# A change to a kernel

A Trainium2 kernel in raw Bass. Each change is traced through the code before it is run; then its result is given, and at the end why.

## The inputs

From the reference program:

~~~python
kernel_name = 'mk_xattn_ffn_d4_seqx_r8_e3e9dd'
~~~

The reference program's inputs, by name, type and shape:

~~~text
x: float32 [8, 256, 128]
ctx_1024: float32 [8, 256, 128]
fside_1x1xSxS2_0: float32 [1, 1, 256, 256]
mask_1x1xSxS2_ik0: int32 [1, 1, 256, 256]
mask_1x1xSxS2_fk0: float32 [1, 1, 256, 256]
mask_1x1xSxS2_ik1: int32 [1, 1, 256, 256]
L0_xattn_wq_w: float32 [128, 128]
L0_xattn_wq_b: float32 [128]
L0_xattn_wk_w: float32 [128, 128]
L0_xattn_wk_b: float32 [128]
L0_xattn_wv_w: float32 [128, 128]
L0_xattn_wv_b: float32 [128]
L0_xattn_out_w: float32 [128, 128]
L0_xattn_out_b: float32 [128]
L0_ffn_gate_w: float32 [128, 8]
L0_ffn_Wg: float32 [8, 128, 256]
L0_ffn_Wu: float32 [8, 128, 256]
L0_ffn_Wd: float32 [8, 256, 128]
L1_xattn_wq: float32 [128, 16, 8]
L1_xattn_wk: float32 [128, 16, 8]
L1_xattn_wv: float32 [128, 16, 8]
L1_xattn_wo: float32 [16, 8, 128]
L1_ffn_w_ln1: float32 [128]
L1_ffn_Wq: float32 [128, 1024]
L1_ffn_Wkva: float32 [128, 48]
L1_ffn_Wkvb: float32 [16, 512]
L1_ffn_Wo: float32 [1024, 128]
L1_ffn_w_ln2: float32 [128]
L1_ffn_Wgate: float32 [128, 8]
L1_ffn_expert_bias: float32 [8]
L1_ffn_Wg: float32 [8, 128, 64]
L1_ffn_Wu: float32 [8, 128, 64]
L1_ffn_Wd: float32 [8, 64, 128]
L1_ffn_sWg: float32 [1, 128, 64]
L1_ffn_sWu: float32 [1, 128, 64]
L1_ffn_sWd: float32 [1, 64, 128]
L2_xattn_Wq: float32 [128, 128]
L2_xattn_bq: float32 [128]
L2_xattn_Wk: float32 [128, 128]
L2_xattn_bk: float32 [128]
L2_xattn_Wv: float32 [128, 128]
L2_xattn_bv: float32 [128]
L2_xattn_Wo: float32 [128, 128]
L2_xattn_bo: float32 [128]
L2_ffn_Wr: float32 [128, 16]
L2_ffn_br: float32 [16]
L2_ffn_W1: float32 [16, 128, 512]
L2_ffn_W3: float32 [16, 128, 512]
L2_ffn_W2: float32 [16, 512, 128]
L2_ffn_gamma: float32 [16, 128]
L2_ffn_beta: float32 [16, 128]
L3_xattn_wq_w: float32 [128, 128]
L3_xattn_wq_b: float32 [128]
L3_xattn_wk_w: float32 [128, 128]
L3_xattn_wk_b: float32 [128]
L3_xattn_wv_w: float32 [128, 128]
L3_xattn_wv_b: float32 [128]
L3_xattn_wo_w: float32 [128, 128]
L3_xattn_wo_b: float32 [128]
L3_ffn_w_gate: float32 [384, 128]
L3_ffn_w_up: float32 [384, 128]
L3_ffn_w_down: float32 [128, 384]
~~~

## The kernel

This version passes the check below. Parts that the changes do not touch are left out, as marked.

~~~python
from contextlib import ExitStack, nullcontext
import concourse.bass as bass
from concourse import mybir
P = 128
D = 128
B, S = 8, 256
NT = B * S // P
PAIR = 2 * S
NPAIR = B // 2
TP = PAIR // P
H, HD = 16, 8
G = 4
HG = H // G
VW = HD + 1
EPS = 1e-5
# ... lines 16 to 23 left out
N_CHOSEN = 512 // 8 * 2
class Parts:
    pass
N_CONST = 4
ATTN_SEMS = """ln_partial ln_stats ln_msq pool_vare rstd_ready xn_ready xn_turned xnt_ready ctx_copied k_projected q_projected
# ... lines 29 to 35 stand in the diff
    SC, PT, PV, MI = c.SC, c.PT, c.PV, c.MI
    scale = 1.0 if kind == "alibi" else HD ** -0.5
    DUOS = H
    PER_B = DUOS // 2
    VD = 32 if mla else HD
    SLOT = 64 if mla else 32
    OT_H = P // SLOT
# ... lines 43 to 49 stand in the diff
        T_BLOCKS = ((0, 0), (0, 1), (1, 0), (1, 1))
    KEYS = (P, S) if mla else (S, S)
    def ot_of_step(st):
        u = st - 2
# ... lines 54 to 75 stand in the diff
        s = stage_sems(nc, scope, name, ATTN_SEMS)
        scope.callback(clear_sems, nc, s)
# ... lines 78 to 93 stand in the diff
        A.pt = sb("pt", [P, 2, 2, 4, P])
        A.ot = sb("ot", [P, S])
        A.rec = sb("rec", [P, 2, OT_H])
        A.attn = sb("attn", [P, 2, 2, H * VD])
        A.attnt = sb("attnt", [P, NA, P])
        A.m01 = sb("m01", [P, 2, S]) if kind in ("alibi", "mul") else None
        A.alibi = sb("alibi", [P, 2, S], BF16) if kind == "alibi" else None
        A.maskt_f = sb("maskt_f", [P, 2, S]) if kind == "alibi" else None
        A.open_k = sb("open_k", [P, S]) if kind == "alibi" else None
        A.open_q = sb("open_q", [P, 2, S]) if kind == "alibi" else None
        A.ctx = None if mla else sb("ctx", [P, PAIR])
# ... lines 105 to 111 stand in the diff
            nc.gpsimd.memset(A.v[:, :, :, :], 1.0).then_inc(s["qbd_zeroed"], 1)
            nc.gpsimd.memset(A.qbd[:, :, :], 0.0).then_inc(s["qbd_zeroed"], 1)
# ... lines 114 to 135 stand in the diff
                            rows = slice(64 * i, 64 * i + 64)
                            ins_ = nc.gpsimd.tensor_tensor(A.qbd[rows, 2 * t + i, :], A.rot[rows, t % 2, 0, :],
                                                           A.rot[rows, t % 2, 1, :], ALU.add)
                        ins_.then_inc(s["q_ready"], 1)
        @block.tensor
        def _(pe):
            pe.wait_ge(W.loaded, W.n_loaded)
            if kind == "alibi":
# ... lines 144 to 184 stand in the diff
                                pe.wait_ge(s["v_ready"], n * TP + t)
                            nc.tensor.matmul(PV[:, :], A.latent[:, t * P:(t + 1) * P], W.wvb[:, :], start=True, stop=True)\
                                .then_inc(s["v_projected"], 1)
                    pe.wait_ge(s["rope_rotated"], (n + 1) * 2)
                    for t in range(PER_B):
                        if t >= 2:
                            pe.wait_ge(s["k_ready"], n * PER_B + t - 1)
                        nc.tensor.matmul(PT[:, t % 2, :], W.wkb[:, t, :], A.latent[:, :], start=True, stop=True)\
                            .then_inc(s["k_projected"], 1)
                    pe.wait_ge(s["q_ready"], n * PER_B + PER_B)
                    pe.wait_ge(s["k_ready"], n * PER_B + PER_B)
# ... lines 196 to 201 stand in the diff
                        h, bank = hh + i, u % 2 * 2 + i
                        for qt in range(2):
                            q0 = b * S + qt * P
                            out = SC[:, bank, qt * S:qt * S + KEYS[qt]]
                            ins_ = nc.tensor.matmul(out, A.qbd[:, h, q0:q0 + P],
                                                    A.kt[:, h // 2 if mla else h // HG, b * S:b * S + KEYS[qt]],
                                                    start=True, stop=kind != "alibi")
                            if kind == "alibi":
                                ins_ = nc.tensor.matmul(out, c.slope_ident[:, h, :], A.alibi[:, qt, :], start=False, stop=True)
                    ins_.then_inc(s["scores_ready"], 1)
# ... lines 212 to 229 stand in the diff
                            h = hh + i
                            r0 = SLOT * (h % OT_H)
                            q0 = P if mla and kt == 1 else 0
                            src = A.pt[:, u % 2, i, 2 * kt:2 * kt + (S - q0) // P, :].rearrange("p b q -> p (b q)")
# ... lines 234 to 252 stand in the diff
                        ins_ = nc.tensor.matmul(MI[:, 0:D], A.attnt[:, a, :], W.wo[:, a, :], start=a == 0, stop=mla and a == NA - 1)
# ... lines 254 to 278 stand in the diff
            if kind in ("alibi", "mul"):
                nc.vector.tensor_scalar(A.m01[:, :, :], W.mask_i[:, :, :], 0.0, None, ALU.not_equal).then_inc(s["setup"], 1)
            if kind == "alibi":
                nc.vector.tensor_scalar(A.maskt_f[:, :, :], W.maskt_i[:, :, :], 0.0, None, ALU.not_equal).then_inc(s["setup"], 1)
                dve.wait_ge(s["setup"], 2)
                nc.vector.tensor_tensor(W.bias[:, :, :], W.bias[:, :, :], A.m01[:, :, :], ALU.mult).then_inc(s["setup"], 1)
                nc.vector.tensor_tensor(A.open_k[:, :], A.maskt_f[:, 0, :], A.maskt_f[:, 1, :], ALU.add).then_inc(s["setup"], 1)
                nc.vector.tensor_scalar(A.m01[:, :, :], A.m01[:, :, :], 1.0, BIG, ALU.subtract, ALU.mult).then_inc(s["setup"], 1)
                dve.wait_ge(s["setup"], 5)
                nc.vector.tensor_tensor(A.alibi[:, :, :], W.bias[:, :, :], A.m01[:, :, :], ALU.add).then_inc(s["setup"], 1)
                dve.wait_ge(s["open_counted"], 1)
                for b in range(2):
                    nc.vector.tensor_scalar(A.open_q[:, b, :], MI[:, 0:S], 0.0, None, ALU.is_gt).then_inc(s["setup"], 1)
# ... lines 292 to 333 stand in the diff
                            dst, src = A.qbd[rows, g * HG + j, :], SC[rows, g, :]
                            if kind == "alibi":
                                ins_ = nc.vector.scalar_tensor_tensor(dst, src, W.bq[rows, g:g + 1],
                                                                      A.open_q[rows, :, :].rearrange("p b s -> p (b s)"),
                                                                      ALU.add, ALU.mult)
                            else:
                                ins_ = nc.vector.tensor_scalar(dst, src, W.bq[rows, g:g + 1], scale, ALU.add, ALU.mult)
                        ins_.then_inc(s["q_ready"], 1)
                def rotate():
                    dve.wait_ge(s["rope_projected"], n + 1)
                    for k in range(2):
                        nc.vector.tensor_tensor(A.rot[:, 0, k, :], PT[:, k, :], W.rope_k[:, k, :], ALU.mult).then_inc(s["rope_rotated"], 1)
                    dve.wait_ge(s["rope_rotated"], (n + 1) * 2)
                    nc.vector.tensor_tensor(A.rope[:, :], A.rot[:, 0, 0, :], A.rot[:, 0, 1, :], ALU.add).then_inc(s["rope_ready"], 1)
                    dve.wait_ge(s["rope_ready"], n + 1)
                    for t in range(PER_B):
                        dve.wait_ge(s["q_projected"], n * PER_B + t + 1)
                        if t >= 2:
                            dve.wait_ge(s["q_ready"], n * PER_B + t - 1)
                        for k in range(2):
                            nc.vector.tensor_tensor(A.rot[:, t % 2, k, :], SC[:, t % 2 * 2 + k, :], W.rope_q[:, k, :], ALU.mult)\
                                .then_inc(s["q_rotated"], 1)
                    for t in range(PER_B):
                        dve.wait_ge(s["k_projected"], n * PER_B + t + 1)
                        nc.vector.tensor_tensor(A.kt[:, t, :], PT[:, t % 2, :], A.rope[:, :], ALU.add).then_inc(s["k_ready"], 1)
                def mask_and_max(u):
                    dve.wait_ge(s["scores_ready"], n * DUOS + u + 1)
# ... lines 361 to 364 left out
                    else:
                        if u >= 2:
                            dve.wait_ge(s["p_ready"], n * DUOS + u - 1)
# ... lines 368 to 374 left out
                                    ALU.mult if kind == "mul" else ALU.add, ALU.max, A.mx[:, u % 2, i, qt:qt + 1])
                        ins_.then_inc(s["masked"], 1)
                    dve.wait_ge(s["masked"], n * DUOS + u + 1)
                    if kind == "alibi" and u >= 2:
# ... lines 379 to 392 stand in the diff
                    nc.vector.reciprocal(A.rec[:, :, :], pv[:, :, :, VD]).then_inc(s["sum_inverted"], 1)
                    dve.wait_ge(s["sum_inverted"], n * OTS + o + 1)
                    for qt in range(2):
                        ins_ = nc.vector.tensor_tensor(
                            A.attn[:, b, qt, h0 * VD:(h0 + OT_H) * VD].rearrange("p (h w) -> p h w", h=OT_H),
                            pv[:, qt, :, 0:VD], A.rec[:, qt, :].unsqueeze(2).to_broadcast([P, OT_H, VD]), ALU.mult)
# ... lines 399 to 439 stand in the diff
                    if u >= 2:
                        act.wait_ge(s["p_turned"], (n * DUOS + u - 1) * 2)
                    for i in range(2):
                        for qt in range(2):
                            keys = KEYS[qt]
                            src = (SC[:, u % 2 * 2 + i, qt * S:qt * S + keys] if kind == "alibi"
# ... lines 446 to 461 stand in the diff
                    else:
                        for j in range(OT_H):
# ... lines 464 to 483 stand in the diff
    with nc.Block() as block:
        @block.gpsimd
        def _(pool):
            for one in s.values():
# ... lines 488 to 490 left out
def gate_tokens(nc, name, c, s, A, kind, src, w_gate, w_col, E, loaded, n_loaded, bias_row=None, keep_rows=None):
    N_IT = NT // TP
    with nc.Block() as block:
        @block.gpsimd
        def _(pool):
            with loop(pool, N_IT) as it:
                pool.wait_ge(s["stats"], it * TP + TP)
                pool.nop(nofuse=True)
                if kind == "rms":
                    nc.gpsimd.tensor_tensor(A.msq[:, :], A.mv[:, :, 0], A.mv[:, :, 0], ALU.mult).then_inc(s["msq"], 1)
                    pool.wait_ge(s["msq"], it + 1)
                    nc.gpsimd.tensor_tensor(A.vare[:, :], A.msq[:, :], A.mv[:, :, 1], ALU.add).then_inc(s["vare"], 1)
                    pool.wait_ge(s["vare"], it * 2 + 1)
                    pool.nop(nofuse=True)
                    nc.gpsimd.tensor_scalar(A.vare[:, :], A.vare[:, :], EPS, None, ALU.add).then_inc(s["vare"], 1)
                    pool.wait_ge(s["vare"], it * 2 + 2)
                else:
                    nc.gpsimd.tensor_scalar(A.vare[:, :], A.mv[:, :, 1], EPS, None, ALU.add).then_inc(s["vare"], 1)
                    pool.wait_ge(s["vare"], it + 1)
                nc.gpsimd.tensor_tensor(A.rstd[:, :], A.vare[:, :], c.mhalf[:, 0:TP], ALU.pow).then_inc(s["rstd"], 1)
# ... lines 511 to 580 left out
def choose_tokens(nc, c, s, A, E):
    CAP = N_CHOSEN
    ROWS = B * E
    MI, PT = c.MI, c.PT
# ... lines 585 to 665 left out
def run_experts(nc, name, c, s, A, n_exp, unroll, IT, src, dst, subs=1, ln=None):
    CH = NT // TP
    UNITS = unroll * CH
    SC, PT = c.SC, c.PT
    n_it = n_exp // unroll
    with nc.Block() as block:
# ... lines 672 to 681 left out
        def _(pe):
            pe.sem_inc(s["down"], 2 * CH)
            with loop(pe, n_it) as it:
                def gate_up(t):
# ... lines 686 to 688 left out
                    for i in range(IT):
                        k = it * (UNITS * IT) + (t * IT + i)
                        pe.wait_ge(s["h_ready"], k + 1)
                        bank = 2 * ((t * IT + i) % 2)
# ... lines 693 to 695 left out
                def down(t):
# ... lines 697 to 699 left out
                    for tt in range(TP):
                        for sub in range(subs):
                            bank = sub if subs == 2 else t % 2
                            rows = slice(64 * sub, 64 * sub + 64) if subs == 2 else slice(0, P)
# ... lines 704 to 720 left out
        def _(dve):
            dve.sem_inc(s["h_ready"], 2)
            dve.sem_inc(s["added"], 2)
            with loop(dve, n_it) as it:
# ... lines 725 to 732 left out
                def add(t):
                    r, ch = t // CH, t % CH
                    dve.wait_ge(s["down"], it * UNITS + t + 1 + 2 * CH)
                    for tt in range(TP):
                        tile = ch * TP + tt
                        for sub in range(subs):
                            if subs == 2 and sub == 1:
                                dve.wait_ge(s["half_added"], it * (UNITS * TP) + t * TP + tt + 1)
                            bank = sub if subs == 2 else t % 2
# ... lines 742 to 756 left out
    A = Parts()
    A.st = sb(f"{name}_st", [P, TP, 6])
    A.mv = sb(f"{name}_mv", [P, TP, 2])
    A.msq = sb(f"{name}_msq", [P, TP])
    A.vare = sb(f"{name}_vare", [P, TP])
    A.rstd = sb(f"{name}_rstd", [P, TP])
    A.xn = sb(f"{name}_xn", [P, TP, D])
    A.xnt4 = sb(f"{name}_xnt4", [P, TP * P])
    A.logits = sb(f"{name}_logits", [P, NT, E])
    A.prob = sb(f"{name}_prob", [P, NT, E])
    A.r1 = sb(f"{name}_r1", [P, NT])
    A.r2 = sb(f"{name}_r2", [P, NT])
    A.gate = sb(f"{name}_gate", [P, NT, n_col])
    A.wg = sb(f"{name}_wg", [P, 2, IT, P])
    A.wu = sb(f"{name}_wu", [P, 2, IT, P])
    A.wd = sb(f"{name}_wd", [P, 2, IT, D])
    A.sg = sb(f"{name}_sg", [P, 2, PAIR])
    A.h = sb(f"{name}_h", [P, 2, IT, PAIR])
    return A
def expert_choice_ffn(nc, c, a, W):
    E = 8
    with ExitStack() as scope:
        def sb(name, shape, dt=F32):
            return scope.enter_context(nc.sbuf_tensor(name, shape, dt))
        A = moe_tiles(sb, "F0", E, E, 2)
        A.cols, A.rows = sb("F0_cols", [P, 2, B, E]), sb("F0_rows", [B * E, S])
        A.left, A.top8 = sb("F0_left", [B * E, S]), sb("F0_top8", [B * E, 8])
        c.xnt = sb("F0_xnt", [P, B * S])
# ... lines 785 to 789 left out
def shared_and_routed_ffn(nc, c, a, W):
    E, PAIRS = 8, 5
    with ExitStack() as scope:
        def sb(name, shape, dt=F32):
            return scope.enter_context(nc.sbuf_tensor(name, shape, dt))
        A = moe_tiles(sb, "F1", E, 2 * PAIRS, 1)
        A.hot1, A.hot2, A.rest = sb("F1_hot1", [P, NT, E]), sb("F1_hot2", [P, NT, E]), sb("F1_rest", [P, NT, E])
        A.r3, A.r4 = sb("F1_r3", [P, NT]), sb("F1_r4", [P, NT])
        s = stage_sems(nc, scope, "F1", GATE_SEMS + ROUTE_SEMS + EXPERT_SEMS)
        scope.callback(clear_sems, nc, s)
        c.xnt = sb("F1_xnt", [P, B * S])
# ... lines 801 to 814 left out
def place_rows(nc, c, s, A):
    PV, MI = c.PV, c.MI
# ... lines 817 to 886 left out
def run_routed_experts(nc, c, s, A, rows_dram, out_dram):
    SC, PT, PV, MI = c.SC, c.PT, c.PV, c.MI
# ... lines 889 to 895 left out
    with nc.Block() as block:
# ... lines 897 to 904 left out
        def _(pe):
            pe.sem_inc(s["xs_turned"], 2)
            pe.wait_ge(s["weights"], 16 * 5)
            with loop(pe, N_IT) as it:
# ... lines 909 to 927 left out
                def down(r):
                    pe.wait_ge(s["ht_ready"], j0 + r + 2)
                    pe.wait_ge(s["y_normed"], j0 + r + 1)
                    bank = PT[:, 1, 0:D] if r % 2 else PV[:, 0:D]
# ... lines 932 to 977 left out
        def _(dve):
            dve.sem_inc(s["h_ready"], 2)
            dve.sem_inc(s["y_normed"], 2)
            with loop(dve, N_IT) as it:
# ... lines 982 to 986 left out
                def moments(r):
                    bank = PT[:, 1, 0:D] if r % 2 else PV[:, 0:D]
# ... lines 989 to 994 left out
                def normalise(r):
                    bank = PT[:, 1, 0:D] if r % 2 else PV[:, 0:D]
                    dve.wait_ge(s["y_rstd"], j0 + r + 1)
                    nc.vector.tensor_scalar(A.yn[:, r % 2, :], bank, A.ymv[:, r % 2, 0:1], A.yrstd[:, r % 2:r % 2 + 1],
                                            ALU.subtract, ALU.mult).then_inc(s["y_normed"], 1)
# ... lines 1000 to 1048 left out
def routed_ffn(nc, c, a, W):
    rows_dram = nc.dram_tensor("routed_rows", (TILES * P, D), F32, kind="Internal").ap()
    out_dram = nc.dram_tensor("routed_out", (TILES * P, D), F32, kind="Internal").ap()
    with ExitStack() as scope:
        def sb(name, shape, dt=F32):
            return scope.enter_context(nc.sbuf_tensor(f"F2_{name}", shape, dt))
        s = stage_sems(nc, scope, "F2", GATE_SEMS + ROUTE_SEMS + PLACE_SEMS + ["xs_even", "xs_odd", "ys_even", "ys_odd"])
        scope.callback(clear_sems, nc, s)
        A = Parts()
        A.prob = sb("prob", [P, NT, E2])
        A.hot1 = sb("hot1", [P, NT, E2])
        A.hot2 = sb("hot2", [P, NT, E2])
        A.rest = sb("rest", [P, NT, E2])
        A.logits = sb("logits", [P, NT, E2])
        A.r1 = sb("r1", [P, NT])
        A.r2 = sb("r2", [P, NT])
        A.r3 = sb("r3", [P, NT])
        A.r4 = sb("r4", [P, NT])
        A.w1 = sb("weight1", [P, NT])
        A.w2 = sb("weight2", [P, NT])
        A.pos = sb("pos", [P, 2, NT], I32)
        A.expert = sb("expert", [P, TILES], I32)
        gw1, gw2 = A.w1, A.w2
        with ExitStack() as inner:
            def sbi(name, shape, dt=F32):
                return inner.enter_context(nc.sbuf_tensor(f"F2_{name}", shape, dt))
# ... lines 1075 to 1097 left out
            with ExitStack() as early:
                def sbe(name, shape, dt=F32):
                    return early.enter_context(nc.sbuf_tensor(f"F2_{name}", shape, dt))
# ... lines 1101 to 1105 left out
            with ExitStack() as early:
                def sbe(name, shape, dt=F32):
                    return early.enter_context(nc.sbuf_tensor(f"F2_{name}", shape, dt))
# ... lines 1109 to 1129 left out
def quantised_ffn(nc, c, a):
    SC, PT, PV, MI = c.SC, c.PT, c.PV, c.MI
    N = B * S
    XS, US, GS, GG, OS = range(5)
    with ExitStack() as scope:
        def sb(name, shape, dt=F32):
            return scope.enter_context(nc.sbuf_tensor(f"F3_{name}", shape, dt))
        s = stage_sems(nc, scope, "F3", QUANT_SEMS)
        scope.callback(clear_sems, nc, s)
        st, mv = sb("ln_stats", [P, NT, 6]), sb("ln_moments", [P, NT, 2])
        vare, rstd = sb("ln_variance", [P, NT]), sb("ln_rstd", [P, NT])
# ... lines 1141 to 1153 left out
            nc.gpsimd.tensor_tensor(rstd[:, :], vare[:, :], c.mhalf[:, 0:NT], ALU.pow).then_inc(s["rstd"], 1)
# ... lines 1155 to 1317 left out
def build(nc, a, out):
    with ExitStack() as top:
        def sb(name, shape, dt=F32):
            return top.enter_context(nc.sbuf_tensor(name, shape, dt))
        def sem(name):
            return top.enter_context(nc.semaphore(name))
        c = Parts()
        c.x = sb("x", [P, NT, D])
        c.ctx = sb("ctx_t", [P, B * S])
        c.ident = sb("ident", [P, P])
        c.mhalf = sb("mhalf", [P, NT])
# ... lines 1329 to 1334 left out
        c.xnt = None
        c.const_ready = sem("const_ready")
        c.SC = top.enter_context(nc.psum_tensor("SC", [P, 4, 512], F32))
        c.PT = top.enter_context(nc.psum_tensor("PT", [P, 2, 512], F32))
        c.PV = top.enter_context(nc.psum_tensor("PV", [P, 512], F32))
        c.MI = top.enter_context(nc.psum_tensor("MI", [P, 512], F32))
        x_loaded, out_stored, zeroed = sem("x_loaded"), sem("out_stored"), sem("zeroed")
        W = []
# ... lines 1343 to 1363 left out
        F1.w_ln = sb("F1_w_ln", [P, 1])
        F1.bias = sb("F1_bias", [1, 8])
# ... lines 1366 to 1369 left out
        F2w.bias = sb("F2_bias", [1, E2])
# ... lines 1371 to 1373 left out
        def sbm(name, shape, dt=F32):
            return latent_scope.enter_context(nc.sbuf_tensor(name, shape, dt))
        M = Parts()
        M.wq = sbm("M_wq", [P, 8, P])
# ... lines 1378 to 1380 left out
        M.wlat = sbm("M_wlat", [P, P])
# ... lines 1382 to 1386 left out
        M.bias = sbm("M_bias", [P, 2, S])
        M.w_ln = sbm("M_w_ln", [P, 1])
# ... lines 1389 to 1446 left out
def lay_out(i):
# ... lines 1448 to 1466 left out
    for l, (wq, wk, wv, wo, bq, bk, bv, bo) in enumerate(layers):
# ... lines 1468 to 1501 left out
    wq, wkva, wkvb = i["L1_ffn_Wq"], i["L1_ffn_Wkva"], i["L1_ffn_Wkvb"]
# ... lines 1503 to 1544 left out
~~~

## The check

Each version is built for the chip and then run in the instruction-level simulator with its race detector on. The run must end, and the outputs must be finite and agree with the reference within bounds. A version can fail by a data race, a semaphore race, a deadlock, NaN or inf, wrong values, a read of memory that it has not written, or a refusal by the build. The simulator fills memory that was never written with NaN and refuses most reads of bytes that still belong to an earlier tile.

## Change 1, to the kernel above

~~~diff
--- before.py
+++ after.py
@@ -29,7 +29,7 @@
     k_ready q_ready v_projected v_ready scores_ready masked max_ready p_ready p_turned pt_low_ready pt_high_ready
     values_weighed ot_ready ot_turned mi_read sum_inverted attn_ready attn_turned attnt_ready out_projected x_updated setup
     qbd_zeroed open_counted h_partial h_stats latent_projected latent_ready rope_projected rope_rotated rope_ready
-    q_rotated""".split()
+    q_rotated q_odd_ready bq_scaled""".split()
 def attention(nc, c, W, name, kind):
     mla = kind == "mla"
     ident, ones_row = c.ident, c.ones_row
@@ -43,7 +43,8 @@
     OTS = 2 * H // OT_H
     VM = VD + 1 if mla else SLOT
     NA = H * VD // P
-    JOBS = 1 + OTS + 4 * 2
+    JOBS = OTS + 4 * 2
+    LATE = 5
     if mla:
         T_BLOCKS = ((0, 0), (0, 1), (1, 1))
     else:
@@ -54,22 +55,23 @@
         return u // (OT_H // 2) if 0 <= u < DUOS and (u + 1) % (OT_H // 2) == 0 else None
     def tail_of_step(st):
         for b in range(2):
-            if st - (PER_B * (b + 1) - 1) in (3, 4):
-                return b, st - (PER_B * (b + 1) - 1) - 3
+            qt = st - (PER_B * (b + 1) - 1) - (3 if mla else 4)
+            if qt in (0, 1):
+                return b, qt
         return None
     def mi_job(what, at):
-        n = 1
-        for st in range(DUOS + 4):
+        n = 0
+        for st in range(DUOS + LATE):
             if tail_of_step(st) is not None:
                 if (what, at) == ("turn_attn", tail_of_step(st)):
                     return n
                 n += 1
+            if tail_of_step(st) is not None:
+                if (what, at) == ("project", tail_of_step(st)):
+                    return n
+                n += 1
             if ot_of_step(st) is not None:
                 if (what, at) == ("turn_back", ot_of_step(st)):
-                    return n
-                n += 1
-            if tail_of_step(st) is not None:
-                if (what, at) == ("project", tail_of_step(st)):
                     return n
                 n += 1
     with ExitStack() as scope:
@@ -78,16 +80,17 @@
         def sb(nm, shape, dt=F32):
             return scope.enter_context(nc.sbuf_tensor(f"{name}_{nm}", shape, dt))
         A = Parts()
-        A.st = sb("st", [P, TP, 6])
-        A.mv = sb("mv", [P, TP, 2])
-        A.vare = sb("vare", [P, TP])
-        A.rstd = sb("rstd", [P, TP])
-        A.xn = sb("xn", [P, TP, D])
-        A.xnt = sb("xnt", [P, PAIR])
+        A.st = sb("st", [P, NT, 6])
+        A.mv = sb("mv", [P, NT, 2])
+        A.vare = sb("vare", [P, NT])
+        A.rstd = sb("rstd", [P, NT])
+        A.xnt = sb("xnt", [P, NPAIR, PAIR])
         A.qbd = sb("qbd", [P, H, PAIR])
         A.kt = sb("kt", [P, PER_B if mla else G, PAIR])
         A.v = sb("v", [P, TP, H, VM])
         A.y = sb("y", [P, 2, 2, 2, S]) if kind != "alibi" else None
+        def xn(tt):
+            return A.y[:, tt // 8, tt // 4 % 2, tt // 2 % 2, tt % 2 * D:(tt % 2 + 1) * D] if mla else c.h[:, tt, :]
         A.mx = sb("mx", [P, 2, 2, 2])
         A.nmx = sb("nmx", [P, 2, 2, 2])
         A.p = sb("p", [P, 2, 2, 2, S])
@@ -105,7 +108,8 @@
         A.latent = sb("latent", [P, PAIR]) if mla else None
         A.rot = sb("rot", [P, 2, 2, PAIR]) if mla else None
         A.rope = sb("rope", [P, PAIR]) if mla else None
-        A.msq = sb("msq", [P, TP]) if mla else None
+        A.msq = sb("msq", [P, NT]) if mla else None
+        A.bq_scaled = sb("bq_scaled", [P, G]) if kind in ("add", "mul") else None
         block = scope.enter_context(nc.Block())
         @block.gpsimd
         def _(pool):
@@ -114,22 +118,20 @@
             if mla:
                 nc.gpsimd.memset(A.ot[:, :], 0.0).then_inc(s["qbd_zeroed"], 1)
                 pool.wait_ge(s["qbd_zeroed"], 3)
-            with pool.Fori(0, NPAIR) as n:
-                pool.wait_ge(s["ln_stats"], n * TP + TP)
-                pool.nop(nofuse=True)
-                nc.gpsimd.tensor_scalar(A.vare[:, :], A.mv[:, :, 1], EPS, None, ALU.add).then_inc(s["pool_vare"], 1)
-                pool.wait_ge(s["pool_vare"], n * (3 if mla else 1) + 1)
-                nc.gpsimd.tensor_tensor(A.rstd[:, :], A.vare[:, :], c.mhalf[:, 0:TP], ALU.pow).then_inc(s["rstd_ready"], 1)
-                if mla:
-                    pool.wait_ge(s["h_stats"], n * TP + TP)
-                    nc.gpsimd.tensor_tensor(A.msq[:, :], A.mv[:, :, 0], A.mv[:, :, 0], ALU.mult).then_inc(s["ln_msq"], 1)
-                    pool.wait_ge(s["ln_msq"], n + 1)
-                    nc.gpsimd.tensor_tensor(A.vare[:, :], A.msq[:, :], A.mv[:, :, 1], ALU.add).then_inc(s["pool_vare"], 1)
-                    pool.wait_ge(s["pool_vare"], n * 3 + 2)
-                    pool.nop(nofuse=True)
-                    nc.gpsimd.tensor_scalar(A.vare[:, :], A.vare[:, :], EPS, None, ALU.add).then_inc(s["pool_vare"], 1)
-                    pool.wait_ge(s["pool_vare"], n * 3 + 3)
-                    nc.gpsimd.tensor_tensor(A.rstd[:, :], A.vare[:, :], c.mhalf[:, 0:TP], ALU.pow).then_inc(s["rstd_ready"], 1)
+            pool.wait_ge(s["ln_stats"], NT)
+            nc.gpsimd.tensor_scalar(A.vare[:, :], A.mv[:, :, 1], EPS, None, ALU.add).then_inc(s["pool_vare"], 1)
+            pool.wait_ge(s["pool_vare"], 1)
+            nc.gpsimd.tensor_tensor(A.rstd[:, :], A.vare[:, :], c.mhalf[:, :], ALU.pow).then_inc(s["rstd_ready"], 1)
+            if mla:
+                pool.wait_ge(s["h_stats"], NT)
+                nc.gpsimd.tensor_tensor(A.msq[:, :], A.mv[:, :, 0], A.mv[:, :, 0], ALU.mult).then_inc(s["ln_msq"], 1)
+                pool.wait_ge(s["ln_msq"], 1)
+                nc.gpsimd.tensor_tensor(A.vare[:, :], A.msq[:, :], A.mv[:, :, 1], ALU.add).then_inc(s["pool_vare"], 1)
+                pool.wait_ge(s["pool_vare"], 2)
+                nc.gpsimd.tensor_scalar(A.vare[:, :], A.vare[:, :], EPS, None, ALU.add).then_inc(s["pool_vare"], 1)
+                pool.wait_ge(s["pool_vare"], 3)
+                nc.gpsimd.tensor_tensor(A.rstd[:, :], A.vare[:, :], c.mhalf[:, :], ALU.pow).then_inc(s["rstd_ready"], 1)
+                with pool.Fori(0, NPAIR) as n:
                     for t in range(PER_B):
                         pool.wait_ge(s["q_rotated"], (n * PER_B + t + 1) * 2)
                         for i in range(2):
@@ -144,41 +146,52 @@
                 pe.wait_ge(c.const_ready, N_CONST)
                 pe.wait_ge(s["setup"], 6)
                 nc.tensor.matmul(MI[:, 0:S], c.ones_mat[:, :], A.open_k[:, :], start=True, stop=True).then_inc(s["open_counted"], 1)
-            with pe.Fori(0, NPAIR) as n:
-                pe.wait_ge(s["xn_ready"], n * TP + TP)
+            for m in range(NPAIR):
+                pe.wait_ge(s["xn_ready"], m * TP + TP)
                 for tt in range(TP):
-                    ins_ = nc.tensor.transpose(MI[:, tt * P:(tt + 1) * P], A.xn[:, tt, :], ident[:, :])
+                    ins_ = nc.tensor.transpose(SC[:, m, tt * P:(tt + 1) * P], xn(m * TP + tt), ident[:, :])
                 ins_.then_inc(s["xn_turned"], 1)
+            pe.wait_ge(s["xnt_ready"], NPAIR)
+            def attend(n, first=False, end=False):
+                xnt = None if end else A.xnt[:, 0, :] if first else A.xnt[:, bass.ds(n, 1), :].rearrange("p o t -> p (o t)")
                 def project_cross():
+                    for g in range(G):
+                        nc.tensor.matmul(SC[:, g, :], W.wq[:, g, :], xnt, start=True, stop=True).then_inc(s["q_projected"], 1)
                     pe.wait_ge(s["ctx_copied"], n + 1)
-                    for g, bank in enumerate((PT[:, 0, :], PT[:, 1, :], PV[:, :])):
+                    if not first:
+                        pe.wait_ge(s["pt_low_ready"], n * DUOS)
+                        pe.wait_ge(s["pt_high_ready"], n * DUOS)
+                    for g, bank in enumerate((PT[:, 0, :], PT[:, 1, :], SC[:, 0, :], SC[:, 1, :])):
+                        if g >= 2:
+                            pe.wait_ge((s["q_ready"], s["q_ready"] if kind == "alibi" else s["q_odd_ready"])[g - 2],
+                                       n * G + g - 1 if kind == "alibi" else n * 2 + 1)
                         nc.tensor.matmul(bank, W.wk[:, g, :], A.ctx[:, :], start=True, stop=True).then_inc(s["k_projected"], 1)
-                    pe.wait_ge(s["xnt_ready"], n + 1)
-                    for g in range(G):
-                        nc.tensor.matmul(SC[:, g, :], W.wq[:, g, :], A.xnt[:, :], start=True, stop=True).then_inc(s["q_projected"], 1)
-                    pe.wait_ge(s["k_ready"], n * G + 1)
-                    nc.tensor.matmul(PT[:, 0, :], W.wk[:, 3, :], A.ctx[:, :], start=True, stop=True).then_inc(s["k_projected"], 1)
-                    pe.wait_ge(s["k_ready"], n * G + 2)
+                    pe.wait_ge(s["q_ready"], n * G + 3 if kind == "alibi" else n * 2 + 2)
                     for tt in range(TP):
-                        out = PT[:, 1, tt * D:(tt + 1) * D]
+                        out = SC[:, 2, tt * D:(tt + 1) * D]
                         nc.tensor.matmul(out, A.ctx[:, tt * P:(tt + 1) * P], W.wv[:, :], start=True, stop=False)
                         ins_ = nc.tensor.matmul(out, ones_row[:, :], W.brow[:, 0, :], start=False, stop=True)
                     ins_.then_inc(s["v_projected"], 1)
-                    pe.wait_ge(s["q_ready"], n * G + G)
                     pe.wait_ge(s["k_ready"], n * G + G)
-                    pe.wait_ge(s["v_ready"], n + 1)
+                    if kind == "alibi":
+                        pe.wait_ge(s["q_ready"], n * G + G)
+                    else:
+                        pe.wait_ge(s["q_odd_ready"], n * 2 + 2)
                 def project_latent():
-                    pe.wait_ge(s["xnt_ready"], n + 1)
-                    nc.tensor.matmul(PV[:, :], W.wlat[:, :], A.xnt[:, :], start=True, stop=True).then_inc(s["latent_projected"], 1)
+                    if not first:
+                        pe.wait_ge(s["ot_ready"], n * OTS)
+                        pe.wait_ge(s["pt_low_ready"], n * DUOS)
+                        pe.wait_ge(s["pt_high_ready"], n * DUOS)
+                    nc.tensor.matmul(PV[:, :], W.wlat[:, :], xnt, start=True, stop=True).then_inc(s["latent_projected"], 1)
                     for k, w in enumerate((W.wkr, W.wks)):
-                        ins_ = nc.tensor.matmul(PT[:, k, :], w[:, :], A.xnt[:, :], start=True, stop=True)
+                        ins_ = nc.tensor.matmul(PT[:, k, :], w[:, :], xnt, start=True, stop=True)
                     ins_.then_inc(s["rope_projected"], 1)
                     pe.wait_ge(s["latent_ready"], n + 1)
                     for t in range(PER_B):
                         if t >= 2:
                             pe.wait_ge(s["q_rotated"], (n * PER_B + t - 1) * 2)
                         for k, w in enumerate((W.wq, W.wqs)):
-                            ins_ = nc.tensor.matmul(SC[:, t % 2 * 2 + k, :], w[:, t, :], A.xnt[:, :], start=True, stop=True)
+                            ins_ = nc.tensor.matmul(SC[:, t % 2 * 2 + k, :], w[:, t, :], xnt, start=True, stop=True)
                         ins_.then_inc(s["q_projected"], 1)
                         if t < TP:
                             if t >= 1:
@@ -196,6 +209,8 @@
                     pe.wait_ge(s["v_ready"], n * TP + TP)
                 def scores(u):
                     b, hh = u // PER_B, u % PER_B * 2
+                    if u == 1 and not mla:
+                        pe.wait_ge(s["v_ready"], n + 1)
                     if u >= 2:
                         pe.wait_ge(s["p_ready"] if kind == "alibi" else s["masked"], n * DUOS + u - 1)
                     for i in range(2):
@@ -212,18 +227,18 @@
                 def turn_probs(u):
                     pe.wait_ge(s["p_ready"], n * DUOS + u + 1)
                     for i, evac in ((0, s["pt_low_ready"]), (1, s["pt_high_ready"])):
-                        if u >= 1:
+                        if u >= 1 or not first:
                             pe.wait_ge(evac, n * DUOS + u)
                         for t, (kt, qt) in enumerate(T_BLOCKS):
                             ins_ = nc.tensor.transpose(PT[:, i, t * P:(t + 1) * P], A.p[:, u % 2, i, qt, kt * P:(kt + 1) * P],
                                                        ident[:, :])
                         ins_.then_inc(s["p_turned"], 1)
-                def weigh_values(u):
+                def weigh_values(u, n):
                     b, hh = u // PER_B, u % PER_B * 2
                     pe.wait_ge(s["pt_low_ready"], n * DUOS + u + 1)
                     pe.wait_ge(s["pt_high_ready"], n * DUOS + u + 1)
                     o = u // (OT_H // 2)
-                    if u % (OT_H // 2) == 0 and o >= 1:
+                    if u % (OT_H // 2) == 0 and (o >= 1 or not first):
                         pe.wait_ge(s["ot_ready"], n * OTS + o)
                     for kt in range(2):
                         for i in range(2):
@@ -234,19 +249,20 @@
                             ins_ = nc.tensor.matmul(PV[r0:r0 + VM, q0:S], A.v[:, 2 * b + kt, h, :], src,
                                                     start=kt == 0, stop=kt == 1)
                     ins_.then_inc(s["values_weighed"], 1)
-                def turn_back(o):
+                def turn_back(o, n):
                     pe.wait_ge(s["ot_ready"], n * OTS + o + 1)
-                    pe.wait_ge(s["mi_read"], n * JOBS + mi_job("turn_back", o))
+                    if mi_job("turn_back", o) or not first:
+                        pe.wait_ge(s["mi_read"], n * JOBS + mi_job("turn_back", o))
                     for qt in range(2):
                         ins_ = nc.tensor.transpose(MI[:, qt * P:(qt + 1) * P], A.ot[:, qt * P:(qt + 1) * P], ident[:, :])
                     ins_.then_inc(s["ot_turned"], 1)
-                def turn_attn(b, qt):
+                def turn_attn(b, qt, n):
                     pe.wait_ge(s["attn_ready"], n * OTS + OTS // 2 * (b + 1))
                     pe.wait_ge(s["mi_read"], n * JOBS + mi_job("turn_attn", (b, qt)))
                     for a in range(NA):
                         ins_ = nc.tensor.transpose(MI[:, a * P:(a + 1) * P], A.attn[:, b, qt, a * P:(a + 1) * P], ident[:, :])
                     ins_.then_inc(s["attn_turned"], 1)
-                def project_out(b, qt):
+                def project_out(b, qt, n):
                     pe.wait_ge(s["attnt_ready"], n * TP + b * 2 + qt + 1)
                     pe.wait_ge(s["mi_read"], n * JOBS + mi_job("project", (b, qt)))
                     for a in range(NA):
@@ -254,25 +270,35 @@
                     if not mla:
                         ins_ = nc.tensor.matmul(MI[:, 0:D], ones_row[:, :], W.brow[:, 1, :], start=False, stop=True)
                     ins_.then_inc(s["out_projected"], 1)
-                if mla:
-                    project_latent()
-                else:
-                    project_cross()
-                scores(0)
-                for st in range(DUOS + 4):
-                    tail, o = tail_of_step(st), ot_of_step(st)
-                    if tail is not None:
-                        turn_attn(*tail)
-                    if st + 1 < DUOS:
-                        scores(st + 1)
+                def step(st, n):
                     if st < DUOS:
                         turn_probs(st)
                     if 1 <= st <= DUOS:
-                        weigh_values(st - 1)
-                    if o is not None:
-                        turn_back(o)
-                    if tail is not None:
-                        project_out(*tail)
+                        weigh_values(st - 1, n)
+                    if tail_of_step(st) is not None:
+                        project_out(*tail_of_step(st), n)
+                    if ot_of_step(st) is not None:
+                        turn_back(ot_of_step(st), n)
+                if not first:
+                    step(DUOS, n - 1)
+                if not end:
+                    (project_latent if mla else project_cross)()
+                    scores(0)
+                for st in range(LATE if end else DUOS):
+                    late = st + DUOS + 1 if st < LATE and not first else 0
+                    if not end and st + 1 < DUOS:
+                        scores(st + 1)
+                    for at, m in ((late, n - 1), (0 if end else st, n)):
+                        if tail_of_step(at) is not None:
+                            turn_attn(*tail_of_step(at), m)
+                    if late:
+                        step(late, n - 1)
+                    if not end:
+                        step(st, n)
+            attend(0, first=True)
+            with pe.Fori(1, NPAIR) as n:
+                attend(n)
+            attend(NPAIR, end=True)
         @block.vector
         def _(dve):
             dve.wait_ge(W.loaded, W.n_loaded)
@@ -292,42 +318,37 @@
                 dve.wait_ge(s["setup"], 8)
             if kind == "mul":
                 dve.wait_ge(s["setup"], 1)
-            with dve.Fori(0, NPAIR) as n:
-                for tt in range(TP):
-                    nc.vector.bn_stats(A.st[:, tt, :], c.x[:, n * TP + tt, :]).then_inc(s["ln_partial"], 1)
-                dve.wait_ge(s["ln_partial"], n * TP + TP)
-                dve.nop(nofuse=True)
-                for tt in range(TP):
-                    nc.vector.bn_aggr(A.mv[:, tt, :], A.st[:, tt, :]).then_inc(s["ln_stats"], 1)
-                dve.wait_ge(s["ln_stats"], n * TP + TP)
-                dve.wait_ge(s["rstd_ready"], n * (2 if mla else 1) + 1)
-                for tt in range(TP):
-                    nc.vector.tensor_scalar(c.h[:, n * TP + tt, :] if mla else A.xn[:, tt, :], c.x[:, n * TP + tt, :],
-                                            A.mv[:, tt, 0:1], A.rstd[:, tt:tt + 1], ALU.subtract, ALU.mult)\
-                        .then_inc(s["h_partial"] if mla else s["xn_ready"], 1)
+            for tt in range(NT):
+                nc.vector.bn_stats(A.st[:, tt, :], c.x[:, tt, :]).then_inc(s["ln_partial"], 1)
+            dve.wait_ge(s["ln_partial"], NT)
+            for tt in range(NT):
+                nc.vector.bn_aggr(A.mv[:, tt, :], A.st[:, tt, :]).then_inc(s["ln_stats"], 1)
+            dve.wait_ge(s["ln_stats"], NT)
+            dve.wait_ge(s["rstd_ready"], 1)
+            for tt in range(NT):
+                nc.vector.tensor_scalar(c.h[:, tt, :], c.x[:, tt, :], A.mv[:, tt, 0:1], A.rstd[:, tt:tt + 1], ALU.subtract, ALU.mult)\
+                    .then_inc(s["h_partial" if mla else "xn_ready"], 1)
+            if mla:
+                dve.wait_ge(s["h_partial"], NT)
+                for tt in range(NT):
+                    nc.vector.bn_stats(A.st[:, tt, :], c.h[:, tt, :]).then_inc(s["h_partial"], 1)
+                dve.wait_ge(s["h_partial"], 2 * NT)
+                for tt in range(NT):
+                    nc.vector.bn_aggr(A.mv[:, tt, :], A.st[:, tt, :]).then_inc(s["h_stats"], 1)
+                dve.wait_ge(s["rstd_ready"], 2)
+                for tt in range(NT):
+                    nc.vector.tensor_scalar(xn(tt), c.h[:, tt, :], A.rstd[:, tt:tt + 1], None, ALU.mult)\
+                        .then_inc(s["xn_ready"], 1)
+            for m in range(NPAIR):
+                dve.wait_ge(s["xn_turned"], m + 1)
                 if mla:
-                    dve.wait_ge(s["h_partial"], n * (2 * TP) + TP)
-                    dve.nop(nofuse=True)
-                    for tt in range(TP):
-                        nc.vector.bn_stats(A.st[:, tt, :], c.h[:, n * TP + tt, :]).then_inc(s["h_partial"], 1)
-                    dve.wait_ge(s["h_partial"], n * (2 * TP) + 2 * TP)
-                    dve.nop(nofuse=True)
-                    for tt in range(TP):
-                        nc.vector.bn_aggr(A.mv[:, tt, :], A.st[:, tt, :]).then_inc(s["h_stats"], 1)
-                    dve.wait_ge(s["rstd_ready"], n * 2 + 2)
-                    for tt in range(TP):
-                        nc.vector.tensor_scalar(A.xn[:, tt, :], c.h[:, n * TP + tt, :], A.rstd[:, tt:tt + 1], None, ALU.mult)\
-                            .then_inc(s["xn_ready"], 1)
-                dve.wait_ge(s["xn_turned"], n + 1)
-                if mla:
-                    nc.vector.tensor_scalar(A.xnt[:, :], MI[:, :], W.w_ln[:, 0:1], None, ALU.mult).then_inc(s["xnt_ready"], 1)
+                    nc.vector.tensor_scalar(A.xnt[:, m, :], SC[:, m, :], W.w_ln[:, 0:1], None, ALU.mult).then_inc(s["xnt_ready"], 1)
                 else:
-                    nc.vector.tensor_copy(A.xnt[:, :], MI[:, :]).then_inc(s["xnt_ready"], 1)
-                dve.wait_ge(s["xnt_ready"], n + 1)
-                dve.sem_inc(s["mi_read"], 1)
+                    nc.vector.tensor_copy(A.xnt[:, m, :], SC[:, m, :]).then_inc(s["xnt_ready"], 1)
+            def attend(n, first=False, end=False):
                 def queries_cross():
                     dve.wait_ge(s["qbd_zeroed"], 2)
-                    for g in range(G):
+                    for g in range(0, G, 1 if kind == "alibi" else 2):
                         dve.wait_ge(s["q_projected"], n * G + g + 1)
                         for j in range(HG):
                             rows = slice(32 * j, 32 * j + 32)
@@ -379,14 +400,14 @@
                         dve.wait_ge(s["p_ready"], n * DUOS + u - 1)
                     nc.vector.tensor_scalar(A.nmx[:, u % 2, :, :], A.mx[:, u % 2, :, :], -1.0, None, ALU.mult)\
                         .then_inc(s["max_ready"], 1)
-                def copy_turned(u):
+                def copy_turned(u, n):
                     dve.wait_ge(s["p_turned"], (n * DUOS + u) * 2 + 1)
                     if u >= 2:
                         dve.wait_ge(s["values_weighed"], n * DUOS + u - 1)
                     nb = len(T_BLOCKS)
                     nc.vector.tensor_copy(A.pt[:, u % 2, 0, 0:nb, :], PT[:, 0, 0:nb * P].rearrange("p (a c) -> p a c", a=nb))\
                         .then_inc(s["pt_low_ready"], 1)
-                def normalise(o):
+                def normalise(o, n):
                     b, h0 = o // (OTS // 2), o % (OTS // 2) * OT_H
                     dve.wait_ge(s["ot_turned"], n * OTS + o + 1)
                     pv = MI[:, 0:2 * P].rearrange("p (q h w) -> p q h w", q=2, h=OT_H)
@@ -399,41 +420,66 @@
                     ins_.then_inc(s["attn_ready"], 1)
                     dve.wait_ge(s["attn_ready"], n * OTS + o + 1)
                     dve.sem_inc(s["mi_read"], 1)
-                def add_to_x(b, qt):
+                def add_to_x(b, qt, n):
                     dve.wait_ge(s["out_projected"], n * TP + b * 2 + qt + 1)
                     xt = (c.h if mla else c.x)[:, n * TP + (b * 2 + qt), :]
                     nc.vector.tensor_tensor(xt, xt, MI[:, 0:D], ALU.add).then_inc(s["mi_read"], 1)
-                if mla:
-                    rotate()
-                else:
-                    queries_cross()
-                for st in range(DUOS + 4):
-                    if st < DUOS:
+                def step(st, n):
+                    if 1 <= st <= DUOS:
+                        copy_turned(st - 1, n)
+                    if tail_of_step(st - 1) is not None:
+                        add_to_x(*tail_of_step(st - 1), n)
+                    if ot_of_step(st - 1) is not None:
+                        normalise(ot_of_step(st - 1), n)
+                if not first:
+                    step(DUOS, n - 1)
+                if not end:
+                    (rotate if mla else queries_cross)()
+                for st in range(LATE if end else DUOS):
+                    if not end:
                         mask_and_max(st)
-                    if 1 <= st <= DUOS:
-                        copy_turned(st - 1)
-                    if ot_of_step(st) is not None:
-                        normalise(ot_of_step(st))
-                    if tail_of_step(st) is not None:
-                        add_to_x(*tail_of_step(st))
+                    if st < LATE and not first:
+                        step(st + DUOS + 1, n - 1)
+                    if not end:
+                        step(st, n)
+            attend(0, first=True)
+            with dve.Fori(1, NPAIR) as n:
+                attend(n)
+            attend(NPAIR, end=True)
         @block.scalar
         def _(act):
             act.wait_ge(W.loaded, W.n_loaded)
             act.wait_ge(s["qbd_zeroed"], 3 if mla else 1)
-            with act.Fori(0, NPAIR) as n:
-                if mla:
+            if kind in ("add", "mul"):
+                nc.scalar.activation(A.bq_scaled[:, :], W.bq[:, :], ACT.Copy, scale=scale).then_inc(s["bq_scaled"], 1)
+                act.wait_ge(s["bq_scaled"], 1)
+                act.wait_ge(s["qbd_zeroed"], 2)
+            def attend(n, first=False, end=False):
+                def latents_and_values():
                     act.wait_ge(s["latent_projected"], n + 1)
                     nc.scalar.copy(A.latent[:, :], PV[:, :]).then_inc(s["latent_ready"], 1)
                     for tt in range(TP):
                         act.wait_ge(s["v_projected"], n * TP + tt + 1)
                         nc.scalar.copy(A.v[:, tt, :, 0:VD], PV[:, :].rearrange("p (h w) -> p h w", h=H)).then_inc(s["v_ready"], 1)
-                else:
-                    nc.scalar.copy(A.ctx[:, :], c.ctx[:, bass.ts(n, PAIR)]).then_inc(s["ctx_copied"], 1)
-                    for g, bank in enumerate((PT[:, 0, :], PT[:, 1, :], PV[:, :], PT[:, 0, :])):
+                def queries_keys_values():
+                    src = c.ctx[:, 0:PAIR] if first else c.ctx[:, bass.ts(n, PAIR)]
+                    nc.scalar.copy(A.ctx[:, :], src).then_inc(s["ctx_copied"], 1)
+                    def queries(g):
+                        act.wait_ge(s["q_projected"], n * G + g + 1)
+                        for j in range(HG):
+                            rows = slice(32 * j, 32 * j + 32)
+                            ins_ = nc.scalar.activation(A.qbd[rows, g * HG + j, :], SC[rows, g, :], ACT.Identity,
+                                                        bias=A.bq_scaled[rows, g:g + 1], scale=scale)
+                        ins_.then_inc(s["q_odd_ready"], 1)
+                    if kind != "alibi":
+                        queries(1)
+                    for g, bank in enumerate((PT[:, 0, :], PT[:, 1, :], SC[:, 0, :], SC[:, 1, :])):
+                        if g == 2 and kind != "alibi":
+                            queries(3)
                         act.wait_ge(s["k_projected"], n * G + g + 1)
                         nc.scalar.activation(A.kt[:, g, :], bank, ACT.Identity, bias=W.bk[:, g:g + 1]).then_inc(s["k_ready"], 1)
                     act.wait_ge(s["v_projected"], n + 1)
-                    nc.scalar.copy(A.v[:, :, :, 0:HD], PT[:, 1, :].rearrange("p (t h w) -> p t h w", t=TP, h=H))\
+                    nc.scalar.copy(A.v[:, :, :, 0:HD], SC[:, 2, :].rearrange("p (t h w) -> p t h w", t=TP, h=H))\
                         .then_inc(s["v_ready"], 1)
                 def exponentials(u):
                     act.wait_ge(s["max_ready"], n * DUOS + u + 1)
@@ -446,16 +492,16 @@
                                    else A.y[:, u % 2, i, qt, 0:keys])
                             ins_ = nc.scalar.activation(A.p[:, u % 2, i, qt, 0:keys], src, ACT.Exp, bias=A.nmx[:, u % 2, i, qt:qt + 1])
                     ins_.then_inc(s["p_ready"], 1)
-                def copy_turned(u):
+                def copy_turned(u, n):
                     act.wait_ge(s["p_turned"], (n * DUOS + u) * 2 + 2)
                     if u >= 2:
                         act.wait_ge(s["values_weighed"], n * DUOS + u - 1)
                     nb = len(T_BLOCKS)
                     nc.scalar.copy(A.pt[:, u % 2, 1, 0:nb, :], PT[:, 1, 0:nb * P].rearrange("p (a c) -> p a c", a=nb))\
                         .then_inc(s["pt_high_ready"], 1)
-                def copy_product(o):
+                def copy_product(o, n):
                     act.wait_ge(s["values_weighed"], n * DUOS + (o + 1) * (OT_H // 2))
-                    if o >= 1:
+                    if o >= 1 or not first:
                         act.wait_ge(s["ot_turned"], n * OTS + o)
                     if not mla:
                         ins_ = nc.scalar.copy(A.ot[:, :], PV[:, 0:S])
@@ -464,20 +510,35 @@
                             rows = slice(SLOT * j, SLOT * j + VM)
                             ins_ = nc.scalar.copy(A.ot[rows, :], PV[rows, 0:S])
                     ins_.then_inc(s["ot_ready"], 1)
-                def copy_attn(b, qt):
+                def copy_attn(b, qt, n):
                     act.wait_ge(s["attn_turned"], n * TP + b * 2 + qt + 1)
                     nc.scalar.copy(A.attnt[:, :, :], MI[:, 0:NA * P].rearrange("p (a q) -> p a q", a=NA)).then_inc(s["attnt_ready"], 1)
                     act.wait_ge(s["attnt_ready"], n * TP + b * 2 + qt + 1)
                     act.sem_inc(s["mi_read"], 1)
-                for st in range(DUOS + 4):
+                def step(st, n):
                     if tail_of_step(st) is not None:
-                        copy_attn(*tail_of_step(st))
-                    if st < DUOS:
+                        copy_attn(*tail_of_step(st), n)
+                    if ot_of_step(st) is not None and not (mla and st > DUOS):
+                        copy_product(ot_of_step(st), n)
+                    if 1 <= st <= DUOS:
+                        copy_turned(st - 1, n)
+                    if mla and st == DUOS:
+                        copy_product(OTS - 1, n)
+                if not first:
+                    step(DUOS, n - 1)
+                if not end:
+                    (latents_and_values if mla else queries_keys_values)()
+                for st in range(LATE if end else DUOS):
+                    if not end:
                         exponentials(st)
-                    if 1 <= st <= DUOS:
-                        copy_turned(st - 1)
-                    if ot_of_step(st + 1) is not None:
-                        copy_product(ot_of_step(st + 1))
+                    if st < LATE and not first:
+                        step(st + DUOS + 1, n - 1)
+                    if not end:
+                        step(st, n)
+            attend(0, first=True)
+            with act.Fori(1, NPAIR) as n:
+                attend(n)
+            attend(NPAIR, end=True)
 def stage_sems(nc, scope, name, names):
     return {n: scope.enter_context(nc.semaphore(f"{name}_{n}")) for n in names}
 def clear_sems(nc, s):
~~~

### Trace

1. The hunks in order.
- Two semaphores are added. `JOBS` drops its leading 1, `LATE = 5` appears, and non-mla tails move one step later. `mi_job` now orders each step as turn_attn, project, turn_back.
- `A.st/mv/vare/rstd/msq` grow to `NT`, and `A.xnt` becomes `[P, NPAIR, PAIR]`. `A.xn` is replaced by `A.y` (mla) or `c.h`. `bq_scaled` is new.
- Pool: the layer norm runs once, and the loop stays only for mla.
- PE: all transposes go to `SC` up front. `attend(n)` is peeled and pipelined, with K in PT0, PT1, SC0, SC1 and V in SC2.
- DVE: one prologue norm, even query groups, and late steps of `n-1`.
- ACT: odd query groups and the same late steps.

2. Prologue, ordinary kinds. DVE waits `ln_partial` NT=16 before `bn_aggr`. Pool waits `ln_stats` 16, then `pool_vare` 1 before `ALU.pow` with `c.mhalf[:, :]`, which is [P, NT] like `rstd`. DVE waits `rstd_ready` 1 before reading `rstd`, so every read after write carries a semaphore. PE waits `xn_ready` 4, 8, 12, 16 and fills SC banks 0 to 3. DVE waits `xn_turned` m+1 and reads bank m while PE writes a later bank. `pe.wait_ge(s["xnt_ready"], NPAIR)` precedes the first reuse of SC.

3. Prologue, mla. Can the second `bn_stats` overwrite `A.st` too early? `ln_stats` 16 was waited. Can the second `bn_aggr` overwrite `mv` under the centring reads? `h_partial` 16 precedes it, and Pool's read of `mv` ended before `rstd_ready` 1. Pool's second `vare` write follows `h_stats` 16, which follows DVE's wait on `rstd_ready` 1. The second `rstd` write follows the same chain, which contains `h_partial`. The in-place add waits `pool_vare` 2 and the pow waits 3. `xn(tt)` in `A.y` reaches indices 1,1,1,128:256 at tt=15, which is 16 disjoint 128-element pieces. The first score write into `A.y` comes after all transposes. This is ordered.

4. Who owns `c.h` in ordinary kinds? DVE writes all 16 tiles before the transposes read them. Its allocation and any outside live contents are in lines left out, so nothing is concluded from them.

5. Step tables.
- Ordinary: `ot_of_step` hits 3,5,...,17 for o=0..7; tails hit 11, 12, 19, 20.
- mla: ot hits 2..17 for o=0..15; tails hit 10, 11, 18, 19.
- Late steps are 17..21. DVE handles `st - 1`, so tail 20 lands on 21, the last one. `range(DUOS + LATE)` reaches 20, which covers every job.
- Jobs per pair are OTS+4+4, equal to `JOBS`.

6. Does the MI order hold where pairs overlap? Ordinary: trip st=0 has turn_back(7, n-1), st=2 has tail (1,0), and st=3 has turn_attn(1,1) and project(1,1), then `turn_back(0, n)` waiting `mi_read` n*JOBS. mla: st=0 has turn_back(15), st=1 and 2 hold the tails, then turn_back(0, n) at st=2. All old jobs come first. Each job waits for the preceding count, so ACT's and DVE's increments of `mi_read` are serial. With `first`, job 0 skips its wait. In alibi MI was read during setup, before DVE gave any `xn_ready`.

7. Does PE hang at that turn_back? Ordinary, st=3: it needs add_to_x(tail 20), in DVE's trip 4 after `mask_and_max(4)`. `scores(4)` was issued at the top of PE trip 3. mla, st=2: it needs DVE trip 3 after `mask_and_max(3)`, and `scores(3)` is already out. A middle trip, ordinary st=11: turn_back(4) needs add_to_x in DVE step 12; `scores(12)` and `turn_probs(11)` are both issued earlier. mla st=10: turn_attn needs normalise(7), in DVE step 10, whose turn_back(7) went out at PE step 9. No cycle appears.

8. ACT in mla at step 16: copy_product(14), copy_turned(15), copy_product(15). The last waits `values_weighed` 16, which needs `pt_high_ready` 16, produced just before it, and `ot_turned` 15 from PE step 16. `not (mla and st > DUOS)` prevents a second copy at 17. Then `project_latent` waits `ot_ready` n*16 before touching PV, so PV is free.

9. Ordinary PV: the product of weigh(15, n-1) stays until ACT's late step 17. `project_cross` no longer uses PV, and weigh(0, n) waits `ot_ready` n*8. Closed.

10. SC in `project_cross`. Non-alibi, n=0: K group 2 into SC0 waits `q_ready` 1 (DVE group 0). Group 3 into SC1 waits `q_odd_ready` 1 (ACT group 1). V into SC2 waits `q_ready` 2. For n=2 these are 5, 5, 6. Alibi, n=0: 1, 2, 3. `scores(0)` writes SC0 and SC1 after `k_ready` 4n+4, so both K copies are read. `scores(1)` writes SC2 and SC3 after `v_ready` n+1, and group 3 was covered by `q_odd_ready` 2n+2 or `q_ready` 4n+4. In the non-alibi kinds DVE and ACT read the query groups from different banks. The Trainium skill's PSUM page says two engines on one bank and quadrant collide; no such pair is left unordered.

11. ACT's order is group 1, K0, K1, group 3, K2, K3, V. All four q matmuls precede K on PE, and K2 needs only DVE group 0, so nothing waits in a circle. ACT computes scale*q + scale*bq, the same value as (q+bq)*scale. `bq_scaled` is written and waited before use. ACT's qbd rows start at 0, 32, 64, 96 after `qbd_zeroed` 2.

12. Buffers across pairs. weigh(15, n-1) and scores(15, n-1) precede the new projections on PE. The Trainium skill's TensorE page states that matmuls complete in program order, so overwrites of `A.v`, `A.kt` and `A.qbd` behind the new projection semaphores are safe. `A.pt` slots are overwritten after `p_turned` of n, which follows step(DUOS). `A.p`, `A.y` and `nmx` are safe since copy_turned(15) waited `p_turned`. `A.ot` waits `ot_turned` n*OTS. `A.ctx` is rewritten after `v_projected` n.

13. Remaining: could `A.attn` be overwritten by normalise(0, n)? It follows `ot_turned` of n, after every turn_attn of n-1. `A.xnt[:, bass.ds(n, 1), :]` is a register-offset moving operand along the free dimension, with partitions still on dim 0. Growth is about 4 KiB per partition; the total cannot be formed.

14. No fault was found in the printed lines. The riskiest new access is K and V landing in SC banks still holding queries, closed by the `q_ready`/`q_odd_ready` waits. The remaining doubt is space and `c.h`, both in omitted lines. The forecast is that the version passes.

Verdict before the run: it passes the check (chance of passing: 85 in 100).

### Result

The version passed the check.

## Why change 1 passed

A near version deadlocked:

~~~text
DeadlockException: Deadlock detected!
simulate(): machine quiescent with 10 timeline(s) still parked — deadlock:
  Core 0: PE waits for ACT, ACT waits for PE.
  The program has branches, so an instruction said to be still to come may never run.
  Core 0: PE is stuck at I-6610 (EventSemaphore, just before kernel.py:185): AM_ot_ready (Sem253) is 15 and must be >= 16. ACT I-8508 (TensorCopy, kernel.py:511) adds 1 on each pass of its loop, and ACT is stuck in that loop at I-8519; 17 more instructions would add to it.
[cut]
~~~

From that version to this one:

~~~diff
--- before.py
+++ after.py
@@ -519,8 +519,10 @@
                     if tail_of_step(st) is not None:
                         copy_attn(*tail_of_step(st), n)
-                    if ot_of_step(st) is not None:
+                    if ot_of_step(st) is not None and not (mla and st > DUOS):
                         copy_product(ot_of_step(st), n)
                     if 1 <= st <= DUOS:
                         copy_turned(st - 1, n)
+                    if mla and st == DUOS:
+                        copy_product(OTS - 1, n)
                 if not first:
                     step(DUOS, n - 1)
~~~

The easiest place to break is the mla handoff of `PV` between pairs. With `OT_H` 2, `OTS` is 16 and `ot_of_step(17)` is 15. PE issues weigh(15, n-1) in `step(DUOS, n - 1)`. `project_latent` then waits `ot_ready` n*16 before writing `PV`.

In the near version, ACT's only `copy_product(15, n-1)` sat in late step 17. That step comes after `latents_and_values`, whose first line waits `latent_projected` n+1. PE gives that increment only after its `ot_ready` wait, so each engine waits for the other. The message agrees: "PE waits for ACT, ACT waits for PE", with `AM_ot_ready` 15 where 16 is needed, which fits n=1. Likely ACT stood at the `latent_projected` wait; the message gives only I-8519, not its line.

The passing version runs `copy_product(OTS - 1, n)` at `st == DUOS`, before `latents_and_values`, and `not (mla and st > DUOS)` stops a second copy. Its own waits are met. `copy_turned(15)` just before it gives the `pt_high_ready` that weigh(15) needs, and `turn_back(14)` in PE's step 16 gives `ot_turned` 15 of that pair.

Ordinary kinds may keep the copy at 17, since `project_cross` neither writes `PV` nor waits `ot_ready`. The deciding rule comes from the code: the increment must precede, on ACT, any wait that PE can satisfy only after receiving it. A chip run: not run.

The trace in hindsight. The forecast was right. Step 8 decided it: copy_product(14), copy_turned(15), copy_product(15) at step 16, with `values_weighed` 16 and `ot_turned` 15 of the pair both obtainable before the `ot_ready` n*16 wait. It stopped at "PV is free" and never named `latent_projected`, the other half of the cycle that a copy at 17 would make. Step 14 ranked the `SC` reuse as the riskiest access, while the near run failed at the `PV` handoff. Step 4 and the total in step 13 rested on left-out lines. The pass settles, for the build and simulator, the doubts of step 14 about space and `c.h`.

To carry over. When loop trips are pipelined so that one pair's last steps run inside the next pair's trip, list every wait at the head of the new trip. Check that the other engine issues each matching increment before any wait of its own that the waiting engine can satisfy only after receiving it.
